# A change to a kernel

A Trainium2 kernel in raw Bass for eight cores. Each change is traced through the code before it is run; then its result is given, and at the end why.

## The inputs

From the reference program:

~~~python
kernel_name = 'mk_seq_postln_d1_jaxref_2048_55da3d'
~~~

The reference program's inputs, by name, type and shape, before any split over the cores:

~~~text
L0_attn_hidden_states: float32 [2, 8192, 2048]
L0_attn_wq_a: float32 [1536, 2048]
L0_attn_q_norm_w: float32 [1536]
L0_attn_wq_b: float32 [3072, 1536]
L0_attn_wkv_a: float32 [576, 2048]
L0_attn_kv_norm_w: float32 [512]
L0_attn_wkv_b: float32 [4096, 512]
L0_attn_wo: float32 [2048, 2048]
L0_ffn_w_gate: int8 [2048, 8192]
L0_ffn_w_up: int8 [2048, 8192]
L0_ffn_w_down: int8 [8192, 2048]
L0_ffn_s_gate: float32 [8192]
L0_ffn_s_up: float32 [8192]
L0_ffn_s_down: float32 [2048]
~~~

## The kernel

This version passes the check below. Parts that the changes do not touch are left out, as marked.

~~~python
import contextlib
import numpy as np
import ml_dtypes
import concourse.bass as bass
import concourse.mybir as mybir
from concourse.bass_utils import run_bass_kernel_spmd
F32 = mybir.dt.float32
BF16 = mybir.dt.bfloat16
I8 = mybir.dt.int8
AF = mybir.ActivationFunctionType
ALU = mybir.AluOpType
AX = mybir.AxisListType
P = 128
B = 2
S = 8192
T = 2048
H = 2048
NH = 16
QL = 1536
KVL = 512
DN = 128
DR = 64
DV = 128
DQ = DN + DR
INTER = 8192
SCALE = float(1.0 / np.sqrt(DQ))
RMS_EPS = 1e-6
LN_EPS = 1e-5
B_OFF = 50.0
N_CORES = 8
NKS = S // P
# ... lines 32 to 34 left out
class Pool:
    def __init__(self, nc):
        self.nc = nc
        self.stack = contextlib.ExitStack()
    def sb(self, name, shape, dtype):
        return self.stack.enter_context(self.nc.sbuf_tensor(name, shape, dtype))
    def ps(self, name, shape, dtype):
        return self.stack.enter_context(self.nc.psum_tensor(name, shape, dtype))
    def free(self):
        self.stack.close()
@contextlib.contextmanager
def fresh_semaphores(nc):
    before = nc.snapshot_sems()
# ... lines 48 to 50 left out
def turn(n, slots):
    return 16 * (n // slots + 1)
def declare(nc):
    d = Tensors()
    def given(name, shape, dtype):
        return nc.dram_tensor(name, shape, dtype, kind="ExternalInput").ap()
    def spilled(name, shape, dtype):
        return nc.dram_tensor(name, shape, dtype, kind="Internal").ap()
# ... lines 59 to 64 left out
    d.wkvb = given("wkvb", [NH, P, 4, 256], F32)
# ... lines 66 to 73 left out
    d.sd = given("sd", [1, H], F32)
    d.cosk = given("cosk", [P, NKS, 32], BF16)
    d.sink = given("sink", [P, NKS, 32], BF16)
    d.cosq = given("cosq", [P, NQT, NH, 32], F32)
    d.sinq = given("sinq", [P, NQT, NH, 32], F32)
    d.ident = given("ident", [P, P], F32)
    d.qfn = spilled("qfn_sp", [NH, P, T], BF16)
    d.qfp = spilled("qfp_sp", [NQT, DR, NH, P], BF16)
    d.ao = spilled("attn_sp", [NH, P, T], BF16)
    d.h1 = spilled("h1_sp", [NQT, P, H], F32)
    d.h1t = spilled("h1t_sp", [NQT, P, H], BF16)
    d.out = nc.dram_tensor("out", [T, H], F32, kind="ExternalOutput").ap()
    return d
# ... lines 87 to 138 stand in the diff
    qnw_bc = m.sb("qnw_bc", [P, QL], F32)
    qnw_row = m.sb("b_qnw", [1, QL], F32)
    wqa = m.sb("wqa_sb", [P, 16, QL], BF16)
    xw = [m.sb(f"b_xw{i}", [P, H], BF16) for i in range(3)]
# ... lines 143 to 147 left out
    ql_ps = [m.ps(f"ql_ps{i}", [P, 512], F32) for i in range(2)]
    trx_ps = [m.ps(f"trx_ps{i}", [P, 2048], BF16) for i in range(2)]
    trb_ps = m.ps("trb_ps", [P, QL], BF16)
    x_ld = [nc.alloc_semaphore(f"b_x_ld{i}") for i in range(3)]
    w_ld = nc.alloc_semaphore("b_w_ld")
# ... lines 153 to 159 left out
    s_add = nc.alloc_semaphore("b_s_add")
# ... lines 161 to 165 left out
    def pool(g):
        g.dma_start(wqa[:], d.wqa.rearrange("a p b -> p a b")).then_inc(w_ld, 16)
# ... lines 168 to 173 left out
    def pe(t):
        def x_transpose(i):
            t.wait_ge(x_ld[i % 3], turn(i, 3))
            if i >= 2:
                t.wait_ge(xcp, i - 1)
            for c in range(16):
                mm = t.transpose(trx_ps[i % 2][:, c * P:(c + 1) * P],
                                 xw[i % 3][:, c * P:(c + 1) * P], k.ident[:])
            mm.then_inc(xtr, 1)
        def q_transpose(i):
# ... lines 184 to 186 left out
            for j in range(12):
                mm = t.transpose(trb_ps[:, j * P:(j + 1) * P],
# ... lines 189 to 362 left out
    def act(sc):
        for h in range(NH):
            if h >= 2:
                sc.wait_ge(qn_st[h % 2], turn(h - 2, 2))
            for w in range(4):
                n = 4 * h + w
                sc.wait_ge(qnm, n + 1)
                sc.copy(qfnb[h % 2][:, w * 512:(w + 1) * 512], qn_ps[n % 2][:]).then_inc(qne, 1)
# ... lines 371 to 400 left out
def stage_kv(nc, d, k, kv_c, k_pe):
# ... lines 402 to 418 left out
    w_ld = nc.alloc_semaphore("a_w_ld")
# ... lines 420 to 427 left out
    sqd = nc.alloc_semaphore("a_sqd")
    lnd = nc.alloc_semaphore("a_lnd")
# ... lines 430 to 432 left out
    tok = nc.alloc_semaphore("a_tok")
# ... lines 434 to 498 left out
    def act(sc):
        def x_copy(i):
            sc.wait_ge(xtr, i + 1)
            if i >= 3:
                sc.wait_ge(kvm, i - 2)
            sc.copy(xT[i % 3][:], tr_ps[place["x", i] % 2].ap().rearrange(
                "p (c f) -> p c f", c=16)).then_inc(xcp, 1)
        x_copy(0)
        x_copy(1)
        for i in range(NKS):
            if i + 2 < NKS:
                x_copy(i + 2)
            sc.wait_ge(kvm, i + 1)
            if i >= 1:
                sc.wait_ge(scl, i)
            sc.activation(sqj[:], kv_ps[i % 2][:, 0:512], AF.Square,
                          accum_out=stat[:, 0:1]).then_inc(sqd, 1)
            sc.wait_ge(sqd, i + 1)
            sc.activation(stat[:, 1:2], stat[:, 0:1], AF.Ln,
                          bias=k.eps_r[:, 0:1], scale=1.0 / KVL).then_inc(lnd, 1)
            sc.wait_ge(lnd, i + 1)
            sc.activation(stat[:, 2:3], stat[:, 1:2], AF.Exp, scale=-0.5).then_inc(rstd, 1)
    def dve(v):
        def kv_copy(i):
            half = tr_ps[place["t", i] % 2]
            at = i * P
# ... lines 525 to 528 left out
            v.tensor_copy(k_pe[DR:P, at:at + P], half.ap()[0:DR, 4 * P:5 * P]).then_inc(tcp, 1)
        v.wait_ge(n_mm, 1)
        v.tensor_copy(kvw_bc[:], kv_ps[0][:, 0:512]).then_inc(n_cp, 1)
        for i in range(NKS):
# ... lines 533 to 542 left out
            v.tensor_scalar(tmpf[:], kv_ps[i % 2][:, 0:512], stat[:, 2:3], None,
                            ALU.mult).then_inc(scl, 1)
# ... lines 545 to 550 left out
            v.tensor_tensor(rope[3][:], pe_in[:, 1, :], cos, ALU.mult).then_inc(r_b, 1)
            v.wait_ge(scl, i + 1)
            v.tensor_tensor(kvtok[i % 2][:], tmpf[:], kvw_bc[:], ALU.mult)
# ... lines 554 to 556 left out
        kv_copy(NKS - 1)
    pool(nc.gpsimd)
    sync(nc.sync)
    pe(nc.tensor)
    act(nc.scalar)
# ... lines 562 to 879 stand in the diff
    pe(nc.tensor)
    act(nc.scalar)
    dve(nc.vector)
    nc.all_engine_barrier()
    m.free()
def stage_out(nc, d, k):
    m = Pool(nc)
    ao = m.sb("d_ao", [P, NH, T], BF16)
    wot = m.sb("wot_sb", [P, 16, H], BF16)
    xo = [m.sb(f"d_xo{i}", [P, H], F32) for i in range(2)]
# ... lines 890 to 908 left out
    lnd = nc.alloc_semaphore("d_lnd")
# ... lines 910 to 938 left out
    def pe(t):
        def transpose(i):
# ... lines 941 to 943 left out
            for c in range(16):
                mm = t.transpose(trd_ps[:, c * P:(c + 1) * P],
# ... lines 946 to 964 left out
    def act(sc):
        for i in range(NQT):
            b = i % 2
            sc.wait_ge(res, 2 * i + 2)
            if i >= 1:
                sc.wait_ge(msq, 2 * i)
                sc.wait_ge(ssq, i)
            sc.activation(sqj[:], h1b[b][:], AF.Square, accum_out=stat[:, 2:3]).then_inc(ssq, 1)
            sc.wait_ge(msq, 2 * i + 2)
            sc.activation(stat[:, 3:4], stat[:, 6:7], AF.Ln, bias=k.eps_l[:, 0:1],
                          scale=1.0 / H).then_inc(lnd, 1)
            sc.wait_ge(lnd, i + 1)
            if i >= 1:
                sc.wait_ge(h1d, i)
            sc.activation(stat[:, 4:5], stat[:, 3:4], AF.Exp, scale=-0.5).then_inc(rstd, 1)
            sc.wait_ge(h1d, i + 1)
            if i >= 2:
                sc.wait_ge(htr, i - 1)
            sc.copy(h1bf[b][:], h1b[b][:]).then_inc(cast, 1)
    def dve(v):
# ... lines 985 to 989 left out
        for i in range(NQT):
            b = i % 2
            for half in range(2):
# ... lines 993 to 998 left out
                part = slice(half * 1024, (half + 1) * 1024)
# ... lines 1000 to 1003 left out
            v.reduce_sum(stat[:, 0:1], h1b[b][:], axis=AX.X).then_inc(ssum, 1)
# ... lines 1005 to 1007 left out
            v.tensor_scalar(stat[:, 1:2], stat[:, 0:1], 1.0 / H, None, ALU.mult).then_inc(mean, 1)
            v.wait_ge(mean, i + 1)
            v.tensor_tensor(stat[:, 5:6], stat[:, 1:2], stat[:, 0:1], ALU.mult).then_inc(msq, 1)
# ... lines 1011 to 1019 left out
            v.tensor_scalar(h1b[b][:], h1b[b][:], stat[:, 4:5], None, ALU.mult).then_inc(h1d, 1)
# ... lines 1021 to 1030 left out
def stage_ffn(nc, d, k):
    NTT = T // 512
    m = Pool(nc)
# ... lines 1034 to 1039 left out
    h1r = [m.sb(f"e_h1r{i}", [P, H], F32) for i in range(2)]
    ob = [m.sb(f"e_ob{i}", [P, H], F32) for i in range(2)]
# ... lines 1042 to 1047 stand in the diff
    ht_ld = [nc.alloc_semaphore(f"e_ht_ld{i}") for i in range(2)]
    gu_ld = [nc.alloc_semaphore(f"e_gu_ld{i}") for i in range(2)]
# ... lines 1050 to 1055 stand in the diff
    dnm = nc.alloc_semaphore("e_dnm")
    scd = nc.alloc_semaphore("e_scd")
# ... lines 1058 to 1062 left out
    lnd = nc.alloc_semaphore("e_lnd")
# ... lines 1064 to 1087 left out
    def sync(s):
# ... lines 1089 to 1091 left out
                            d.h1t[tt * 4 + j].rearrange("p (c f) -> p c f", c=16)
                            ).then_inc(ht_ld[tt % 2], 16)
# ... lines 1094 to 1099 stand in the diff
            if tt + 1 < NTT:
                if tt >= 1:
                    s.wait_ge(gum, 64 * tt)
                ht_load(tt + 1)
            for pp in range(2):
                pr = tt * 2 + pp
# ... lines 1106 to 1108 left out
                for j in range(2):
                    n = pr * 2 + j
                    s.wait_ge(outd, n + 1)
                    s.dma_start(d.out[n * P:(n + 1) * P, :], ob[j][:]).then_inc(o_st[j], 16)
# ... lines 1113 to 1118 stand in the diff
                it = tt * 64 + iw
                t.wait_ge(gu_ld[it % 2], 2 * turn(it, 2))
# ... lines 1121 to 1126 left out
                for c in range(16):
                    mm = t.matmul(u_ps[it % 2][:], uw[it % 2][:, c, :], h1t[tt % 2][:, c, :],
                                  start=(c == 0), stop=(c == 15))
                mm.then_inc(gum, 1)
            for sw in range(4):
                pp = sw // 2
                n_sw = tt * 4 + sw
                for g2 in range(32):
                    n = n_sw * 32 + g2
# ... lines 1136 to 1141 stand in the diff
                        ic = g2 * 2 + i2
                        for j in range(2):
                            tok = slice((pp * 2 + j) * P, (pp * 2 + j + 1) * P)
                            t.matmul(d_ps[j][:, 0:512], fuse[:, ic, tok],
                                     wd[n % 5][:, i2, 0:512], start=(ic == 0), stop=(ic == 63))
                            mm = t.matmul(d_ps[j][:, 512:1024], fuse[:, ic, tok],
                                          wd[n % 5][:, i2, 512:1024],
                                          start=(ic == 0), stop=(ic == 63))
                    mm.then_inc(dnm, 1)
    def act(sc):
        for tt in range(NTT):
            for iw in range(64):
                it = tt * 64 + iw
                sc.wait_ge(gum, it + 1)
                if it >= 2:
                    sc.wait_ge(fsd, it - 1)
                sc.activation(silu[it % 2][:], g_ps[it % 2][:], AF.Silu,
                              scale=k.sg[:, iw:iw + 1]).then_inc(sld, 1)
            for n in range(tt * 4, tt * 4 + 4):
                sc.wait_ge(cen, n + 1)
                if n >= 1:
                    sc.wait_ge(ssq, n)
                    sc.wait_ge(lnd, n)
                sc.activation(sqj[:], oc[:], AF.Square, accum_out=stat[:, 2:3]).then_inc(ssq, 1)
                sc.wait_ge(ssq, n + 1)
                sc.activation(stat[:, 3:4], stat[:, 2:3], AF.Ln, bias=k.eps_l[:, 0:1],
                              scale=1.0 / H).then_inc(lnd, 1)
                sc.wait_ge(lnd, n + 1)
                if n >= 1:
# ... lines 1171 to 1176 stand in the diff
                v.wait_ge(sld, it + 1)
                if iw == 0 and tt >= 1:
                    v.wait_ge(dnm, 128 * tt)
                v.scalar_tensor_tensor(fuse[:, iw, :], u_ps[it % 2][:], k.su[:, iw:iw + 1],
                                       silu[it % 2][:], ALU.mult, ALU.mult).then_inc(fsd, 1)
            for pp in range(2):
                pr = tt * 2 + pp
                for oh in range(2):
                    part = slice(oh * 1024, (oh + 1) * 1024)
                    for j in range(2):
# ... lines 1187 to 1189 left out
                        if oh == 0:
# ... lines 1191 to 1197 stand in the diff
                                     h1r[j][:, part]).then_inc(dev, 1)
                for j in range(2):
# ... lines 1200 to 1203 left out
                    v.reduce_sum(stat[:, 0:1], ob[j][:], axis=AX.X).then_inc(ssum, 1)
# ... lines 1205 to 1207 left out
                    v.tensor_scalar(stat[:, 1:2], stat[:, 0:1], 1.0 / H, None,
                                    ALU.mult).then_inc(mean, 1)
# ... lines 1210 to 1217 left out
                    v.tensor_scalar(ob[j][:], oc[:], stat[:, 4:5], None,
                                    ALU.mult).then_inc(outd, 1)
# ... lines 1220 to 1226 left out
def build_program():
    nc = bass.Bass("TRN2", target_bir_lowering=False)
    d = declare(nc)
    keep = Pool(nc)
# ... lines 1231 to 1239 left out
    kv_c = kv.sb("kv_c", [P, 4, S], BF16)
    k_pe = kv.sb("k_pe", [P, S], BF16)
# ... lines 1242 to 1278 left out
    wkvb = np.stack([
        np.ascontiguousarray(
            wkv_bT[:, h * 256:(h + 1) * 256].reshape(4, P, 256).transpose(
                1, 0, 2))
        for h in range(NH)], 0)
# ... lines 1284 to 1294 left out
    ident = np.eye(P, dtype=np.float32)
# ... lines 1296 to 1310 left out
        sd=sd_r, ident=ident,
# ... lines 1312 to 1330 left out
    full = np.stack(outs, 0).reshape(B, S, H)
    return full.astype(np.float32)
~~~

## The check

Each version is built for the chip and then run in the instruction-level simulator with its race detector on. The run must end, and the outputs must be finite and agree with the reference within bounds. A version can fail by a data race, a semaphore race, a deadlock, NaN or inf, wrong values, a read of memory that it has not written, or a refusal by the build. The simulator fills memory that was never written with NaN and refuses most reads of bytes that still belong to an earlier tile. The race detector takes semaphore waits and drains, with what follows from them, as order. Queue order serves between TensorE's matmuls and transposes, except in the row-tile case below; on another engine it does not order a compute instruction's write after an earlier compute instruction's read, whatever the distance. It also counts as data races, when nothing orders them, two engines on one PSUM bank and 32-partition quadrant, reads included; two matmuls from different row tiles of one tiling mode into one bank and quadrant; and two Pool instructions in which different Q7 cores both read or both write the same 16 partitions, the cores being counted from each operand's start partition. A wait on an engine's compute instruction covers its earlier compute instructions. Most reads of SBUF or PSUM bytes last written under another tensor's name are refused, padding included.

## Change 1, to the kernel above

~~~diff
--- before.py
+++ after.py
@@ -87,52 +87,28 @@
 def constants(nc, d, keep):
     k = Tensors()
     k.ident = keep.sb("ident_bf", [P, P], BF16)
-    k.ones_bf = keep.sb("ones_bf", [P, 1], BF16)
-    k.ones_f = keep.sb("ones_f", [P, 1], F32)
     k.onesr_f = keep.sb("onesr_f", [1, P], F32)
-    k.sd_bc = keep.sb("sd_bc", [P, H], F32)
     k.sg = keep.sb("sg_sb", [P, 64], F32)
     k.su = keep.sb("su_sb", [P, 64], F32)
     k.eps_r = keep.sb("eps_r", [P, 1], F32)
     k.eps_l = keep.sb("eps_l", [P, 1], F32)
-    tmp = Pool(nc)
-    sd_row = tmp.sb("c_sd", [1, H], F32)
-    ps = tmp.ps("c_ps", [P, 512], F32)
     s_ident = nc.alloc_semaphore("k_ident")
     s_load = nc.alloc_semaphore("k_load")
-    s_ones = nc.alloc_semaphore("k_ones")
-    s_mm = nc.alloc_semaphore("k_mm")
-    s_cp = nc.alloc_semaphore("k_cp")
     def pool(g):
         g.dma_start(k.ident[:], d.ident).then_inc(s_ident, 16)
+        g.wait_ge(s_ident, 16)
     def sync(s):
-        s.dma_start(sd_row[:], d.sd).then_inc(s_load, 16)
         s.dma_start(k.sg[:], d.sg).then_inc(s_load, 16)
         s.dma_start(k.su[:], d.su).then_inc(s_load, 16)
-    def pe(t):
-        t.wait_ge(s_load, 48)
-        t.wait_ge(s_ident, 16)
-        t.wait_ge(s_ones, 1)
-        for j in range(4):
-            if j >= 1:
-                t.wait_ge(s_cp, j)
-            t.matmul(ps[:], k.onesr_f[:], sd_row[0:1, j * 512:(j + 1) * 512],
-                     start=True, stop=True).then_inc(s_mm, 1)
+        s.wait_ge(s_load, 32)
     def dve(v):
-        v.memset(k.ones_bf[:], 1.0)
-        v.memset(k.ones_f[:], 1.0)
         v.memset(k.eps_r[:], RMS_EPS)
         v.memset(k.eps_l[:], LN_EPS)
-        v.memset(k.onesr_f[:], 1.0).then_inc(s_ones, 1)
-        for j in range(4):
-            v.wait_ge(s_mm, j + 1)
-            v.tensor_copy(k.sd_bc[:, j * 512:(j + 1) * 512], ps[:]).then_inc(s_cp, 1)
+        v.memset(k.onesr_f[:], 1.0)
     pool(nc.gpsimd)
     sync(nc.sync)
-    pe(nc.tensor)
     dve(nc.vector)
     nc.all_engine_barrier()
-    tmp.free()
     return k
 def stage_q_lora(nc, d, k, q_lora):
     m = Pool(nc)
@@ -562,318 +538,429 @@
     dve(nc.vector)
     nc.all_engine_barrier()
     m.free()
+BEHIND = {
+    2: (("kf", 0), ("kf", 1)),
+    6: (("sum", 1),),
+    18: (("kf", 2), ("kf", 3)),
+    34: (("nk", 0), ("kf", 4), ("kf", 5)),
+    50: (("kf", 6), ("kf", 7)),
+    66: (("vv", 0), ("vv", 1)),
+    70: (("sum", 0),),
+    82: (("nk", 1), ("vv", 2), ("vv", 3)),
+    98: (("nq", 0), ("vv", 4), ("vv", 5)),
+    114: (("row", 0), ("vv", 6), ("vv", 7)),
+    122: (("bias", 0),),
+}
+AHEAD = (
+    ("np", 0), ("np", 1), ("kf", 0), ("kf", 1), ("kf", 2), ("kf", 3), ("nk", 0),
+    ("kf", 4), ("kf", 5), ("kf", 6), ("kf", 7), ("nk", 1), ("vv", 0), ("vv", 1), ("vv", 2),
+    ("vv", 3), ("nq", 0), ("vv", 4), ("vv", 5), ("row", 0), ("vv", 6), ("vv", 7), ("bias", 0),
+)
+NST = 2 * NKS
+RING = 3
+def tasks_behind(h, n):
+    out = []
+    for kind, i in BEHIND.get(n, ()):
+        if kind == "sum":
+            if i == 0 or h >= 1:
+                out.append((kind, h - i, i))
+        elif h + 1 < NH:
+            out.append((kind, h + 1, i))
+    return out
+def ring_turns():
+    uses = [(kind, 0, i) for kind, i in AHEAD]
+    for h in range(NH):
+        for n in range(NST):
+            uses.append(("s", h, n))
+            uses += tasks_behind(h, n)
+    uses.append(("sum", NH - 1, 1))
+    return {use: r for r, use in enumerate(uses)}
 def stage_attention(nc, d, k, kv_c, k_pe):
     HF = T // 2
-    NIT = 2 * NKS
     m = Pool(nc)
-    kf = m.sb("kf_sb", [P, S], BF16)
-    vt = m.sb("V_sb", [P, NKS, DV], BF16)
+    kf = [m.sb(f"kf{i}", [P, S], BF16) for i in range(2)]
+    vt = [m.sb(f"V{i}", [P, NKS, DV], BF16) for i in range(2)]
     qfn = [m.sb(f"qfn{i}", [P, T], BF16) for i in range(2)]
     qfp = [m.sb(f"qfp{i}", [P, T], BF16) for i in range(2)]
-    atb = m.sb("at_sb", [P, 4, HF], BF16)
-    sqb = [m.sb(f"sqb{i}", [P, 512], BF16) for i in range(2)]
-    sqp = [m.sb(f"sqp{i}", [DR, 512], BF16) for i in range(2)]
-    rb = m.sb("rb_sb", [P, HF], F32)
-    lac = m.sb("lac_sb", [P, 2, HF], F32)
-    aob = [m.sb(f"aob{i}", [P, T], BF16) for i in range(2)]
-    rl = m.sb("rl_sb", [1, HF], F32)
-    bias = m.sb("bias_sb", [P, 1], F32)
-    mstat = m.sb("mstat", [1, 8], F32)
-    kpe2 = m.sb("kpe2s", [DR, S], BF16)
+    at = m.sb("at_sb", [P, 6, HF], BF16)
+    lac = m.sb("lac_sb", [P, 2 * HF], F32)
+    lsum = m.sb("lsum_sb", [P, HF], F32)
+    avs = m.sb("avs_sb", [P, HF], F32)
+    aob = [m.sb(f"aob{i}", [P, HF], BF16) for i in range(2)]
     wkvb = [m.sb(f"wkvb{i}", [P, 4, 256], BF16) for i in range(2)]
-    scp = [m.ps(f"scp{i}", [P, HF], F32) for i in range(2)]
+    sq = m.sb("sq_sb", [P, 8 * 512], BF16)
+    ident_f = m.sb("c_ident_f", [P, P], F32)
+    ones_p = m.sb("c_ones_p", [P, P], F32)
+    ones_c = m.sb("c_ones_c", [P, 32], BF16)
+    kpm = m.sb("kpm_sb", [P, 4], F32)
+    mst = m.sb("mst_sb", [P, 4], F32)
+    mx = m.sb("mx_sb", [1, 8], F32)
+    bias = m.sb("bias_sb", [P, 2], F32)
+    scp = [m.ps(f"scp{i}", [P, HF], F32) for i in range(RING)]
     avp = m.ps("avp", [P, HF], F32)
-    lp = m.ps("lp", [P, HF], F32)
+    c_ld = nc.alloc_semaphore("c_c_ld")
+    c_set = nc.alloc_semaphore("c_c_set")
     w_ld = [nc.alloc_semaphore(f"c_w_ld{i}") for i in range(2)]
     q_ld = [nc.alloc_semaphore(f"c_q_ld{i}") for i in range(2)]
     o_st = [nc.alloc_semaphore(f"c_o_st{i}") for i in range(2)]
-    kpq = nc.alloc_semaphore("c_kpq")
-    kfm = nc.alloc_semaphore("c_kfm")
-    kfe = nc.alloc_semaphore("c_kfe")
+    full = nc.alloc_semaphore("c_full")
+    free = [nc.alloc_semaphore(f"c_free{i}") for i in range(RING)]
     sqd = nc.alloc_semaphore("c_sqd")
-    nrm = nc.alloc_semaphore("c_nrm")
-    mxa = nc.alloc_semaphore("c_mxa")
     mxd = nc.alloc_semaphore("c_mxd")
-    vvm = nc.alloc_semaphore("c_vvm")
-    vve = nc.alloc_semaphore("c_vve")
     rtd = nc.alloc_semaphore("c_rtd")
-    bsd = nc.alloc_semaphore("c_bsd")
-    scm = nc.alloc_semaphore("c_scm")
-    exd = nc.alloc_semaphore("c_exd")
     lad = nc.alloc_semaphore("c_lad")
     avm = nc.alloc_semaphore("c_avm")
     aod = nc.alloc_semaphore("c_aod")
-    lrm = nc.alloc_semaphore("c_lrm")
     rcd = nc.alloc_semaphore("c_rcd")
-    bcd = nc.alloc_semaphore("c_bcd")
-    rbd = nc.alloc_semaphore("c_rbd")
     aom = nc.alloc_semaphore("c_aom")
+    ring = ring_turns()
+    def bank(use):
+        return scp[ring[use] % RING]
+    def written(use):
+        return ring[use] + 1
+    def emptied(use):
+        return free[ring[use] % RING], ring[use] // RING + 1
+    def squared(h, i):
+        return 2 + 9 * h + i + 1
+    def added(g):
+        ps, ks = divmod(g, NKS)
+        return 32 * ps + max(ks // 2 - 1, 0) + 1
     def pool(g):
         for h in range(NH):
             if h >= 2:
-                g.wait_ge(vvm, 16 * (h - 1))
+                g.wait_ge(full, written(("vv", h - 2, 7)))
             g.dma_start(wkvb[h % 2][:], d.wkvb[h]).then_inc(w_ld[h % 2], 16)
     def sync(s):
         def q_load(h):
             b = h % 2
             if h >= 2:
-                s.wait_ge(scm, (h - 1) * NIT)
-                s.wait_ge(sqd, 20 * (h - 1))
+                s.wait_ge(full, written(("s", h - 2, NST - 1)))
             s.dma_start(qfn[b][:], d.qfn[h]).then_inc(q_ld[b], 16)
             s.dma_start(qfp[b].ap()[0:DR].rearrange("p (n f) -> p n f", f=P),
                         d.qfp[:, :, h, :].rearrange("n p f -> p n f")).then_inc(q_ld[b], 16)
             s.dma_start(qfp[b].ap()[DR:P].rearrange("p (n f) -> p n f", f=P),
                         d.qfp[:, :, h, :].rearrange("n p f -> p n f")).then_inc(q_ld[b], 16)
-        def o_store(h):
-            s.wait_ge(aom, 2 * h + 2)
-            s.dma_start(d.ao[h], aob[h % 2][:]).then_inc(o_st[h % 2], 16)
+        def o_store(h, qh):
+            s.wait_ge(aom, 2 * h + qh + 1)
+            s.dma_start(d.ao[h][:, qh * HF:(qh + 1) * HF], aob[qh][:]).then_inc(o_st[qh], 16)
+        s.dma_start(ident_f[:], d.ident).then_inc(c_ld, 16)
         q_load(0)
+        q_load(1)
         for h in range(NH):
-            if h + 1 < NH:
+            if h >= 1:
+                o_store(h - 1, 1)
+            if h >= 1 and h + 1 < NH:
                 q_load(h + 1)
+            o_store(h, 0)
+        o_store(NH - 1, 1)
+        for b in range(2):
+            s.wait_ge(o_st[b], 16 * NH)
+    def pe(t):
+        def room(use):
+            r = ring[use]
+            if r >= RING:
+                t.wait_ge(free[r % RING], r // RING)
+        def key_part(h, i):
+            room(("kf", h, i))
+            if i == 0:
+                t.wait_ge(w_ld[h % 2], turn(h, 2))
+            for half in range(2):
+                at0 = i * 1024 + half * 512
+                for c in range(4):
+                    mm = t.matmul(bank(("kf", h, i))[:, half * 512:(half + 1) * 512],
+                                  wkvb[h % 2][:, c, 0:DN], kv_c[:, c, at0:at0 + 512],
+                                  start=(c == 0), stop=(c == 3))
+            mm.then_inc(full, 1)
+        def value_part(h, i):
+            room(("vv", h, i))
+            for sl in range(8):
+                at0 = (i * 8 + sl) * P
+                for c in range(4):
+                    mm = t.matmul(bank(("vv", h, i))[:, sl * P:(sl + 1) * P],
+                                  kv_c[:, c, at0:at0 + P], wkvb[h % 2][:, c, DN:256],
+                                  start=(c == 0), stop=(c == 3))
+            mm.then_inc(full, 1)
+        def norms_rope(i):
+            room(("np", 0, i))
+            t.wait_ge(c_set, 1)
+            t.wait_ge(sqd, i + 1)
+            for half in range(2):
+                for g in range(4):
+                    at0 = (half * 4 + g) * 512
+                    mm = t.matmul(bank(("np", 0, i))[32 * g:32 * g + 32, half * 512:(half + 1) * 512],
+                                  ones_c[0:DR, :], sq[0:DR, at0:at0 + 512],
+                                  start=True, stop=True, tile_position=(0, 32 * g))
+            mm.then_inc(full, 1)
+        def norms_keys(h, i):
+            room(("nk", h, i))
+            t.wait_ge(sqd, squared(h, 4 * i + 3))
+            for half in range(2):
+                for g in range(4):
+                    at0 = (half * 4 + g) * 512
+                    mm = t.matmul(bank(("nk", h, i))[32 * g:32 * g + 32, half * 512:(half + 1) * 512],
+                                  ones_c[:], sq[:, at0:at0 + 512],
+                                  start=True, stop=True, tile_position=(0, 32 * g))
+            mm.then_inc(full, 1)
+        def norms_queries(h):
+            room(("nq", h, 0))
+            t.wait_ge(sqd, squared(h, 8))
+            for g in range(4):
+                t.matmul(bank(("nq", h, 0))[32 * g:32 * g + 32, 0:512], ones_c[:],
+                         sq[:, g * 512:(g + 1) * 512],
+                         start=True, stop=False, tile_position=(0, 32 * g))
+            for g in range(4):
+                mm = t.matmul(bank(("nq", h, 0))[32 * g:32 * g + 32, 0:512], ones_c[0:DR, :],
+                              sq[0:DR, 2048 + g * 512:2048 + (g + 1) * 512],
+                              start=False, stop=True, tile_position=(0, 32 * g))
+            mm.then_inc(full, 1)
+        def norms_row(h):
+            room(("row", h, 0))
+            t.wait_ge(c_ld, 16)
+            t.wait_ge(mxd, 2 * h + 1)
+            t.wait_ge(*emptied(("nq", h, 0)))
+            t.matmul(bank(("row", h, 0))[0:1, 0:P], mst[:, 3:4], ident_f[:], start=True, stop=True)
+            t.matmul(bank(("row", h, 0))[0:1, P:2 * P], mst[:, 2:3], ident_f[:],
+                     start=True, stop=True).then_inc(full, 1)
+        def bound(h):
+            room(("bias", h, 0))
+            t.wait_ge(rtd, 2 * h + 2)
+            t.matmul(bank(("bias", h, 0))[:, 0:1], k.onesr_f[:], mx[0:1, 4:5],
+                     start=True, stop=True).then_inc(full, 1)
+        def row_sums(h, qh):
+            room(("sum", h, qh))
+            t.wait_ge(lad, 32 * (2 * h + qh + 1))
+            for o in (0, 512):
+                mm = t.matmul(bank(("sum", h, qh))[:, o:o + 512], ones_p[:], lsum[:, o:o + 512],
+                              start=True, stop=True)
+            mm.then_inc(full, 1)
+        def task(kind, h, i):
+            if kind == "kf":
+                key_part(h, i)
+            elif kind == "vv":
+                value_part(h, i)
+            elif kind == "np":
+                norms_rope(i)
+            elif kind == "nk":
+                norms_keys(h, i)
+            elif kind == "nq":
+                norms_queries(h)
+            elif kind == "row":
+                norms_row(h)
+            elif kind == "bias":
+                bound(h)
+            else:
+                row_sums(h, i)
+        def scores(h, n):
+            qh, ks = divmod(n, NKS)
+            q0, b, use = qh * HF, h % 2, ("s", h, n)
+            for o in (0, 512):
+                t.matmul(bank(use)[:, o:o + 512], kf[b][:, ks * P:(ks + 1) * P],
+                         qfn[b][:, q0 + o:q0 + o + 512], start=True, stop=False)
+            t.matmul(bank(use)[:, 0:512], k_pe[0:DR, ks * P:(ks + 1) * P],
+                     qfp[b][0:DR, q0:q0 + 512],
+                     start=False, stop=True, tile_position=(0, 0))
+            t.matmul(bank(use)[:, 512:1024], k_pe[DR:P, ks * P:(ks + 1) * P],
+                     qfp[b][DR:P, q0 + 512:q0 + 1024],
+                     start=False, stop=True, tile_position=(DR, 0)).then_inc(full, 1)
+        def weighted(g):
+            h, ks, ps = g // NST, g % NKS, g // NKS
+            t.wait_ge(*emptied(("s", h, g % NST)))
+            if ks == 0 and ps >= 1:
+                t.wait_ge(aod, ps)
+            for o in (0, 512):
+                mm = t.matmul(avp[:, o:o + 512], vt[h % 2][:, ks, :], at[:, g % 6, o:o + 512],
+                              start=(ks == 0), stop=(ks == NKS - 1))
+            if ks == NKS - 1:
+                mm.then_inc(avm, 1)
+        def step(h, n):
+            g = h * NST + n
+            room(("s", h, n))
+            scores(h, n)
+            if g >= 3:
+                weighted(g - 3)
+        for kind, i in AHEAD:
+            task(kind, 0, i)
+        for h in range(NH):
+            for n in range(NST):
+                if n == 0:
+                    t.wait_ge(q_ld[h % 2], 48 * (h // 2 + 1))
+                    t.wait_ge(*emptied(("vv", h, 7)))
+                step(h, n)
+                for kind, to, i in tasks_behind(h, n):
+                    task(kind, to, i)
+        for g in range(NH * NST - 3, NH * NST):
+            weighted(g)
+        row_sums(NH - 1, 1)
+    def act(sc):
+        def evict(kind, h, i):
+            use = (kind, h, i)
+            sc.wait_ge(full, written(use))
+            if kind == "kf":
+                sc.copy(kf[h % 2][:, i * 1024:(i + 1) * 1024], bank(use)[:]).then_inc(emptied(use)[0], 1)
+            else:
+                sc.copy(vt[h % 2][:, i * 8:(i + 1) * 8, :], bank(use).ap().rearrange(
+                    "p (sl f) -> p sl f", sl=8)).then_inc(emptied(use)[0], 1)
+        def root(h):
+            sc.wait_ge(mxd, 2 * h + 2)
+            sc.activation(mx[:, 3:4], mx[:, 2:3], AF.Ln, scale=1.0404).then_inc(rtd, 1)
+            sc.wait_ge(rtd, 2 * h + 1)
+            sc.activation(mx[:, 4:5], mx[:, 3:4], AF.Exp, scale=0.5).then_inc(rtd, 1)
+        def reciprocal(h, qh):
+            use = ("sum", h, qh)
+            ps = 2 * h + qh
+            sc.wait_ge(full, written(use))
+            sc.activation(lsum[:], bank(use)[:], AF.Ln).then_inc(emptied(use)[0], 1)
+            sc.wait_ge(*emptied(use))
+            sc.activation(lsum[:], lsum[:], AF.Exp, scale=-1.0).then_inc(rcd, 1)
+        def step(h, n):
+            use, g = ("s", h, n), h * NST + n
+            sc.wait_ge(full, written(use))
+            if n == 0:
+                sc.wait_ge(*emptied(("bias", h, 0)))
+            if g >= 6:
+                sc.wait_ge(lad, added(g - 6))
+            sc.activation(at[:, g % 6, :], bank(use)[:], AF.Exp, bias=bias[:, h % 2:h % 2 + 1],
+                          scale=SCALE).then_inc(emptied(use)[0], 1)
+        for kind, i in AHEAD:
+            if kind in ("kf", "vv"):
+                evict(kind, 0, i)
+        root(0)
+        for h in range(NH):
+            for n in range(NST):
+                step(h, n)
+                for kind, to, i in tasks_behind(h, n):
+                    if kind in ("kf", "vv"):
+                        evict(kind, to, i)
+                    elif kind == "sum":
+                        reciprocal(to, i)
+                if n == 119 and h + 1 < NH:
+                    root(h + 1)
+        reciprocal(NH - 1, 1)
+    def dve(v):
+        def squares_rope(i):
+            if i >= 1:
+                v.wait_ge(full, written(("np", 0, i - 1)))
+            part = k_pe[0:DR, i * 4096:(i + 1) * 4096]
+            v.tensor_tensor(sq[0:DR, :], part, part, ALU.mult).then_inc(sqd, 1)
+        def squares_keys(h, i):
+            v.wait_ge(*emptied(("kf", h, i)))
+            if i == 0:
+                v.wait_ge(full, written(("nq", h - 1, 0) if h >= 1 else ("np", 0, 1)))
+            if i == 4:
+                v.wait_ge(full, written(("nk", h, 0)))
+            part = kf[h % 2][:, i * 1024:(i + 1) * 1024]
+            v.tensor_tensor(sq[:, (i % 4) * 1024:(i % 4 + 1) * 1024], part, part,
+                            ALU.mult).then_inc(sqd, 1)
+        def squares_queries(h):
+            v.wait_ge(full, written(("nk", h, 1)))
+            v.wait_ge(q_ld[h % 2], 48 * (h // 2 + 1))
+            v.tensor_tensor(sq[:, 0:T], qfn[h % 2][:], qfn[h % 2][:], ALU.mult)
+            v.tensor_tensor(sq[0:DR, T:2 * T], qfp[h % 2][0:DR, :], qfp[h % 2][0:DR, :],
+                            ALU.mult).then_inc(sqd, 1)
+        def most_rope(i):
+            use = ("np", 0, i)
+            v.wait_ge(full, written(use))
+            v.reduce_max(kpm[:, i:i + 1], bank(use)[:], axis=AX.X).then_inc(emptied(use)[0], 1)
+        def most_keys(h, i):
+            use = ("nk", h, i)
+            v.wait_ge(full, written(use))
+            v.reduce_max(mst[:, i:i + 1], bank(use)[:], axis=AX.X).then_inc(emptied(use)[0], 1)
+            if i == 1:
+                v.wait_ge(*emptied(use))
+                v.scalar_tensor_tensor(mst[:, 3:4], mst[:, 0:1], mst[:, 1:2], kpm[:, 2:3],
+                                       ALU.max, ALU.add).then_inc(mxd, 1)
+        def most_queries(h):
+            use = ("nq", h, 0)
+            v.wait_ge(full, written(use))
+            v.reduce_max(mst[:, 2:3], bank(use)[:, 0:512], axis=AX.X).then_inc(emptied(use)[0], 1)
+        def most_row(h):
+            use = ("row", h, 0)
+            v.wait_ge(full, written(use))
+            v.reduce_max(mx[:, 0:2], bank(use).ap()[0:1, 0:2 * P].rearrange(
+                "p (two f) -> p two f", two=2), axis=AX.X).then_inc(emptied(use)[0], 1)
+            v.wait_ge(*emptied(use))
+            v.tensor_tensor(mx[:, 2:3], mx[:, 0:1], mx[:, 1:2], ALU.mult).then_inc(mxd, 1)
+        def bound(h):
+            use = ("bias", h, 0)
+            v.wait_ge(full, written(use))
+            v.tensor_scalar(bias[:, h % 2:h % 2 + 1], bank(use)[:, 0:1], -SCALE, B_OFF,
+                            ALU.mult, ALU.add).then_inc(emptied(use)[0], 1)
+        def add_pair(h, n):
+            g = h * NST + n
+            ps, ks = divmod(g, NKS)
+            if ks == 1:
+                return
+            v.wait_ge(*emptied(("s", h, n)))
+            pair = at.ap()[:, (g - 1) % 6:(g - 1) % 6 + 2, :].rearrange("p two f -> p (two f)")
+            if ks == 3:
+                first = at.ap()[:, (g - 3) % 6:(g - 3) % 6 + 2, :].rearrange("p two f -> p (two f)")
+                if ps >= 1:
+                    v.wait_ge(lad, 32 * ps)
+                v.tensor_tensor(lac[:], first, pair, ALU.add).then_inc(lad, 1)
+            else:
+                v.wait_ge(lad, added(g) - 1)
+                v.tensor_tensor(lac[:], lac[:], pair, ALU.add).then_inc(lad, 1)
+        def close_pass(h, qh):
+            ps = 2 * h + qh
+            v.wait_ge(avm, ps + 1)
+            if ps >= 1:
+                v.wait_ge(aom, ps)
+            v.tensor_copy(avs[:], avp[:]).then_inc(aod, 1)
+            v.wait_ge(lad, 32 * ps + 31)
+            v.tensor_tensor(lsum[:], lac[:, 0:HF], lac[:, HF:2 * HF], ALU.add).then_inc(lad, 1)
+        def out_scale(h, qh):
+            ps = 2 * h + qh
+            v.wait_ge(rcd, ps + 1)
+            v.wait_ge(aod, ps + 1)
             if h >= 1:
-                o_store(h - 1)
-        o_store(NH - 1)
-        for b in range(2):
-            s.wait_ge(o_st[b], 16 * (NH // 2))
-    def pe(t):
-        def norm_k(h, tc):
-            t.wait_ge(sqd, 20 * h + tc + 1)
-            if h + tc >= 1:
-                t.wait_ge(mxd, 21 * h + tc)
-            if tc == 0 and h >= 1:
-                t.wait_ge(rbd, 2 * h - 1)
-            t.matmul(lp[0:1, 0:512], k.ones_bf[:], sqb[tc % 2][:], start=True, stop=False)
-            t.matmul(lp[0:1, 0:512], k.ones_bf[0:DR, :], kpe2[:, tc * 512:(tc + 1) * 512],
-                     start=False, stop=True).then_inc(nrm, 1)
-        def row_sum(h, qh, dst):
-            ph = 2 * h + qh
-            t.wait_ge(lad, (ph + 1) * NKS)
-            t.wait_ge(bsd, h + 1)
-            if qh == 1:
-                t.wait_ge(aod, ph + 1)
-            elif ph >= 1:
-                t.wait_ge(rbd, ph)
-            for o in (0, 512):
-                mm = t.matmul(dst[0:1, o:o + 512], k.ones_f[:], lac[:, qh, o:o + 512],
-                              start=True, stop=True)
-            mm.then_inc(lrm, 1)
-        def row_spread(h, qh, dst):
-            ph = 2 * h + qh
-            t.wait_ge(rcd, 2 * (ph + 1))
-            for o in (0, 512):
-                mm = t.matmul(dst[:, o:o + 512], k.onesr_f[:], rl[0:1, o:o + 512],
-                              start=True, stop=True)
-            mm.then_inc(bcd, 1)
+                v.wait_ge(o_st[qh], 16 * h)
+            v.tensor_tensor(aob[qh][:], avs[:], lsum[:], ALU.mult).then_inc(aom, 1)
+        v.memset(ones_p[:], 1.0)
+        v.memset(ones_c[:], 1.0).then_inc(c_set, 1)
+        squares_rope(0)
+        most_rope(0)
+        squares_rope(1)
+        most_rope(1)
+        v.wait_ge(*emptied(("np", 0, 1)))
+        v.tensor_max(kpm[:, 2:3], kpm[:, 0:1], kpm[:, 1:2]).then_inc(c_set, 1)
+        v.wait_ge(c_set, 2)
+        for i in range(4):
+            squares_keys(0, i)
+        most_keys(0, 0)
+        for i in range(4, 8):
+            squares_keys(0, i)
+        most_keys(0, 1)
+        squares_queries(0)
+        most_queries(0)
+        most_row(0)
+        bound(0)
         for h in range(NH):
-            b = h % 2
-            t.wait_ge(w_ld[b], turn(h, 2))
-            for tc in range(16):
-                n = 16 * h + tc
-                if tc == 1 and h >= 1:
-                    row_sum(h - 1, 1, avp)
-                if tc == 4 and h >= 1:
-                    row_spread(h - 1, 1, avp)
-                if n >= 2:
-                    t.wait_ge(kfe, n - 1)
-                if tc < 2 and h >= 1:
-                    t.wait_ge(exd, NIT * h)
-                for c in range(4):
-                    mm = t.matmul(scp[tc % 2][:, 0:512], wkvb[b][:, c, 0:DN],
-                                  kv_c[:, c, tc * 512:(tc + 1) * 512],
-                                  start=(c == 0), stop=(c == 3))
-                mm.then_inc(kfm, 1)
-                if tc >= 1:
-                    norm_k(h, tc - 1)
-            norm_k(h, 15)
-            for vg in range(16):
-                n = 16 * h + vg
-                if n >= 2:
-                    t.wait_ge(vve, n - 1)
-                if vg < 2:
-                    t.wait_ge(kfe, 16 * h + 16)
-                for sl in range(4):
-                    for c in range(4):
-                        mm = t.matmul(scp[vg % 2][:, sl * P:(sl + 1) * P],
-                                      kv_c[:, c, (vg * 4 + sl) * P:(vg * 4 + sl + 1) * P],
-                                      wkvb[b][:, c, DN:256], start=(c == 0), stop=(c == 3))
-                mm.then_inc(vvm, 1)
-            for qc in range(4):
-                t.wait_ge(sqd, 20 * h + 17 + qc)
-                t.wait_ge(mxd, 21 * h + 16 + qc)
-                t.matmul(lp[0:1, 0:512], k.ones_bf[:], sqb[qc % 2][:], start=True, stop=False)
-                t.matmul(lp[0:1, 0:512], k.ones_bf[0:DR, :], sqp[qc % 2][:],
-                         start=False, stop=True).then_inc(nrm, 1)
-            t.wait_ge(rtd, h + 1)
-            t.wait_ge(mxd, 21 * h + 21)
-            t.matmul(lp[:, 0:1], k.onesr_f[:], mstat[0:1, 5:6],
-                     start=True, stop=True).then_inc(nrm, 1)
-            for j in range(NIT + 2):
-                if j < NIT:
-                    qh, ks = divmod(j, NKS)
-                    q0 = qh * HF
-                    n = h * NIT + j
-                    if n >= 2:
-                        t.wait_ge(exd, n - 1)
-                    if j < 2:
-                        t.wait_ge(vve, 16 * h + 16)
-                    for o in (0, 512):
-                        t.matmul(scp[n % 2][:, o:o + 512], kf[:, ks * P:(ks + 1) * P],
-                                 qfn[b][:, q0 + o:q0 + o + 512], start=True, stop=False)
-                    t.matmul(scp[n % 2][:, 0:512], k_pe[0:DR, ks * P:(ks + 1) * P],
-                             qfp[b][0:DR, q0:q0 + 512],
-                             start=False, stop=True, tile_position=(0, 0))
-                    t.matmul(scp[n % 2][:, 512:1024], k_pe[DR:P, ks * P:(ks + 1) * P],
-                             qfp[b][DR:P, q0 + 512:q0 + 1024],
-                             start=False, stop=True, tile_position=(DR, 0)).then_inc(scm, 1)
-                if j >= 2:
-                    qh, ks = divmod(j - 2, NKS)
-                    n = h * NIT + j - 2
-                    t.wait_ge(exd, n + 1)
-                    if ks == 0 and n >= 1:
-                        t.wait_ge(aod, 2 * h + qh)
-                        if qh == 0:
-                            t.wait_ge(rbd, 2 * h)
-                    for o in (0, 512):
-                        mm = t.matmul(avp[:, o:o + 512], vt[:, ks, :], atb[:, n % 4, o:o + 512],
-                                      start=(ks == 0), stop=(ks == NKS - 1))
-                    if ks == NKS - 1:
-                        mm.then_inc(avm, 1)
-                if j == NKS + 3:
-                    row_sum(h, 0, lp)
-                if j == NKS + 5:
-                    row_spread(h, 0, lp)
-        row_sum(NH - 1, 1, avp)
-        row_spread(NH - 1, 1, avp)
-    def act(sc):
-        def row_recip(h, qh, dst):
-            ph = 2 * h + qh
-            sc.wait_ge(lrm, ph + 1)
-            if ph >= 1:
-                sc.wait_ge(bcd, ph)
-            sc.activation(rl[:], dst[0:1, 0:HF], AF.Ln).then_inc(rcd, 1)
-            sc.wait_ge(rcd, 2 * ph + 1)
-            sc.activation(rl[:], rl[0:1, 0:HF], AF.Exp, scale=-1.0).then_inc(rcd, 1)
-        def row_copy(h, qh, dst):
-            ph = 2 * h + qh
-            sc.wait_ge(bcd, ph + 1)
-            if ph >= 1:
-                sc.wait_ge(aom, ph)
-            sc.copy(rb[:], dst[:, 0:HF]).then_inc(rbd, 1)
-        for h in range(NH):
-            for tc in range(16):
-                n = 16 * h + tc
-                if tc == 1 and h >= 1:
-                    row_recip(h - 1, 1, avp)
-                if tc == 4 and h >= 1:
-                    row_copy(h - 1, 1, avp)
-                sc.wait_ge(kfm, n + 1)
-                if tc < 2 and h >= 1:
-                    sc.wait_ge(scm, NIT * h)
-                sc.copy(kf[:, tc * 512:(tc + 1) * 512], scp[tc % 2][:, 0:512]).then_inc(kfe, 1)
-            sc.wait_ge(mxd, 21 * h + 21)
-            sc.activation(mstat[:, 5:6], mstat[:, 4:5], AF.Sqrt, scale=1.0404).then_inc(rtd, 1)
-            for j in range(NIT):
-                n = h * NIT + j
-                sc.wait_ge(scm, n + 1)
-                if j == 0:
-                    sc.wait_ge(bsd, h + 1)
-                if n >= 4:
-                    sc.wait_ge(lad, n - 3)
-                sc.activation(atb[:, n % 4, :], scp[n % 2][:], AF.Exp,
-                              bias=bias[:, 0:1], scale=SCALE).then_inc(exd, 1)
-                if j == NKS + 3:
-                    row_recip(h, 0, lp)
-                if j == NKS + 5:
-                    row_copy(h, 0, lp)
-        row_recip(NH - 1, 1, avp)
-        row_copy(NH - 1, 1, avp)
-    def dve(v):
-        def max_k(h, tc):
-            v.wait_ge(nrm, 21 * h + tc + 1)
-            if h + tc >= 1:
-                v.wait_ge(mxd, 21 * h + tc)
-            if tc == 0:
-                v.reduce_max(mstat[:, 0:1], lp[0:1, 0:512], axis=AX.X).then_inc(mxd, 1)
-            else:
-                v.reduce_max(mstat[:, 1:2], lp[0:1, 0:512], axis=AX.X).then_inc(mxa, 1)
-                v.wait_ge(mxa, 18 * h + tc)
-                v.tensor_max(mstat[:, 0:1], mstat[:, 0:1], mstat[:, 1:2]).then_inc(mxd, 1)
-        def out_copy(h, qh):
-            ph = 2 * h + qh
-            v.wait_ge(avm, ph + 1)
-            if h >= 2 and qh == 0:
-                v.wait_ge(o_st[h % 2], turn(h - 2, 2))
-            v.tensor_copy(aob[h % 2][:, qh * HF:(qh + 1) * HF], avp[:]).then_inc(aod, 1)
-        def out_scale(h, qh):
-            ph = 2 * h + qh
-            v.wait_ge(rbd, ph + 1)
-            v.wait_ge(aod, ph + 1)
-            half = aob[h % 2][:, qh * HF:(qh + 1) * HF]
-            v.tensor_tensor(half, half, rb[:], ALU.mult).then_inc(aom, 1)
-        for tc in range(16):
-            part = k_pe[0:DR, tc * 512:(tc + 1) * 512]
-            v.tensor_tensor(kpe2[:, tc * 512:(tc + 1) * 512], part, part,
-                            ALU.mult).then_inc(kpq, 1)
-        v.wait_ge(kpq, 16)
-        for h in range(NH):
-            b = h % 2
-            for tc in range(16):
-                if tc == 4 and h >= 1:
+            for n in range(NST):
+                if n % 2:
+                    add_pair(h, n)
+                if n == 63:
+                    close_pass(h, 0)
+                if n == 75:
+                    out_scale(h, 0)
+                if n == 127:
+                    close_pass(h, 1)
+                if n == 11 and h >= 1:
                     out_scale(h - 1, 1)
-                v.wait_ge(kfe, 16 * h + tc + 1)
-                if tc >= 2:
-                    v.wait_ge(nrm, 21 * h + tc - 1)
-                elif h >= 1:
-                    v.wait_ge(nrm, 21 * h)
-                part = kf[:, tc * 512:(tc + 1) * 512]
-                v.tensor_tensor(sqb[tc % 2][:], part, part, ALU.mult).then_inc(sqd, 1)
-                if tc >= 1:
-                    max_k(h, tc - 1)
-            max_k(h, 15)
-            for vg in range(16):
-                v.wait_ge(vvm, 16 * h + vg + 1)
-                v.tensor_copy(vt[:, vg * 4:(vg + 1) * 4, :],
-                              scp[vg % 2].ap()[:, 0:512].rearrange(
-                                  "p (sl f) -> p sl f", sl=4)).then_inc(vve, 1)
-            v.wait_ge(q_ld[b], 48 * (h // 2 + 1))
-            for qc in range(4):
-                v.wait_ge(nrm, 21 * h + 16 + max(qc - 1, 0))
-                pn = qfn[b][:, qc * 512:(qc + 1) * 512]
-                pp = qfp[b][0:DR, qc * 512:(qc + 1) * 512]
-                v.tensor_tensor(sqb[qc % 2][:], pn, pn, ALU.mult)
-                v.tensor_tensor(sqp[qc % 2][:], pp, pp, ALU.mult).then_inc(sqd, 1)
-                v.wait_ge(nrm, 21 * h + 17 + qc)
-                v.wait_ge(mxd, 21 * h + 16 + qc)
-                if qc == 0:
-                    v.reduce_max(mstat[:, 2:3], lp[0:1, 0:512], axis=AX.X).then_inc(mxd, 1)
-                else:
-                    v.reduce_max(mstat[:, 3:4], lp[0:1, 0:512], axis=AX.X).then_inc(mxa, 1)
-                    v.wait_ge(mxa, 18 * h + 15 + qc)
-                    v.tensor_max(mstat[:, 2:3], mstat[:, 2:3], mstat[:, 3:4]).then_inc(mxd, 1)
-            v.wait_ge(mxd, 21 * h + 20)
-            v.tensor_tensor(mstat[:, 4:5], mstat[:, 0:1], mstat[:, 2:3], ALU.mult).then_inc(mxd, 1)
-            if h >= 1:
-                v.wait_ge(exd, NIT * h)
-            v.wait_ge(nrm, 21 * h + 21)
-            v.tensor_scalar(bias[:], lp[:, 0:1], -SCALE, B_OFF, ALU.mult, ALU.add).then_inc(bsd, 1)
-            for j in range(NIT):
-                qh, ks = divmod(j, NKS)
-                n = h * NIT + j
-                ph = 2 * h + qh
-                v.wait_ge(exd, n + 1)
-                if ks == 0:
-                    if ph >= 2:
-                        v.wait_ge(lrm, ph - 1)
-                    v.tensor_copy(lac[:, qh, :], atb[:, n % 4, :]).then_inc(lad, 1)
-                else:
-                    v.wait_ge(lad, n)
-                    v.tensor_tensor(lac[:, qh, :], lac[:, qh, :], atb[:, n % 4, :],
-                                    ALU.add).then_inc(lad, 1)
-                if ks == NKS - 1:
-                    out_copy(h, qh)
-                if j == NKS + 3:
-                    out_scale(h, 0)
+                if h + 1 < NH:
+                    if n in (5, 21, 37, 53):
+                        i = (n - 5) // 8
+                        squares_keys(h + 1, i)
+                        squares_keys(h + 1, i + 1)
+                    if n in (33, 81):
+                        most_keys(h + 1, n // 64)
+                    if n == 85:
+                        squares_queries(h + 1)
+                    if n == 97:
+                        most_queries(h + 1)
+                    if n == 113:
+                        most_row(h + 1)
+                    if n == 121:
+                        bound(h + 1)
         out_scale(NH - 1, 1)
     pool(nc.gpsimd)
     sync(nc.sync)
@@ -1042,6 +1129,8 @@
     oc = m.sb("e_oc", [P, H], F32)
     stat = m.sb("e_stat", [P, 8], F32)
     sqj = m.sb("e_sqj", [P, H], BF16)
+    sd_bc = m.sb("sd_bc", [P, H], F32)
+    sd_row = m.sb("e_sd", [1, H], F32)
     g_ps = [m.ps(f"e_g{i}", [P, 512], F32) for i in range(2)]
     u_ps = [m.ps(f"e_u{i}", [P, 512], F32) for i in range(2)]
     d_ps = [m.ps(f"e_d{i}", [P, 1024], F32) for i in range(2)]
@@ -1050,6 +1139,9 @@
     wd_ld = [nc.alloc_semaphore(f"e_wd_ld{i}") for i in range(5)]
     hr_ld = [nc.alloc_semaphore(f"e_hr_ld{i}") for i in range(2)]
     o_st = [nc.alloc_semaphore(f"e_o_st{i}") for i in range(2)]
+    sd_ld = nc.alloc_semaphore("e_sd_ld")
+    sd_mm = nc.alloc_semaphore("e_sd_mm")
+    sd_cp = nc.alloc_semaphore("e_sd_cp")
     gum = nc.alloc_semaphore("e_gum")
     sld = nc.alloc_semaphore("e_sld")
     fsd = nc.alloc_semaphore("e_fsd")
@@ -1094,6 +1186,7 @@
         def hr_load(pr):
             for j in range(2):
                 s.dma_start(h1r[j][:], d.h1[2 * pr + j]).then_inc(hr_ld[j], 16)
+        s.dma_start(sd_row[:], d.sd).then_inc(sd_ld, 16)
         ht_load(0)
         hr_load(0)
         for tt in range(NTT):
@@ -1113,6 +1206,11 @@
         for j in range(2):
             s.wait_ge(o_st[j], 16 * (NQT // 2))
     def pe(t):
+        t.wait_ge(sd_ld, 16)
+        for o in range(4):
+            mm = t.matmul(d_ps[o // 2][:, (o % 2) * 512:(o % 2 + 1) * 512], k.onesr_f[:],
+                          sd_row[0:1, o * 512:(o + 1) * 512], start=True, stop=True)
+        mm.then_inc(sd_mm, 1)
         for tt in range(NTT):
             t.wait_ge(ht_ld[tt % 2], 64 * (tt // 2 + 1))
             for iw in range(64):
@@ -1136,6 +1234,8 @@
                     if sw == 0:
                         t.wait_ge(fsd, tt * 64 + g2 * 2 + 2)
                     t.wait_ge(wd_ld[n % 5], turn(n, 5))
+                    if n == 0:
+                        t.wait_ge(sd_cp, 1)
                     if g2 == 0 and n_sw >= 1:
                         t.wait_ge(dev, 2 * n_sw)
                     for i2 in range(2):
@@ -1171,6 +1271,10 @@
                     sc.wait_ge(outd, n)
                 sc.activation(stat[:, 4:5], stat[:, 3:4], AF.Exp, scale=-0.5).then_inc(rstd, 1)
     def dve(v):
+        v.wait_ge(sd_mm, 1)
+        v.tensor_copy(sd_bc[:, 0:1024], d_ps[0][:])
+        v.tensor_copy(sd_bc[:, 1024:2048], d_ps[1][:]).then_inc(sd_cp, 1)
+        v.wait_ge(sd_cp, 1)
         for tt in range(NTT):
             for iw in range(64):
                 it = tt * 64 + iw
@@ -1191,7 +1295,7 @@
                             v.wait_ge(hr_ld[j], 16 * (pr + 1))
                             if pr >= 1:
                                 v.wait_ge(o_st[j], 16 * pr)
-                        v.scalar_tensor_tensor(ob[j][:, part], d_ps[j][:], 1.0, k.sd_bc[:, part],
+                        v.scalar_tensor_tensor(ob[j][:, part], d_ps[j][:], 1.0, sd_bc[:, part],
                                                ALU.mult, ALU.mult).then_inc(scd, 1)
                         v.wait_ge(scd, 4 * pr + 2 * oh + j + 1)
                         v.tensor_add(ob[j][:, part], ob[j][:, part],
~~~

### Trace

1. Hunks, in order.
 - `constants`: drops `ones_bf`, `ones_f`, `sd_bc`, its PE loop, and `s_ones`, `s_mm`, `s_cp`. Pool and sync now wait for their own DMAs.
 - `BEHIND`, `AHEAD`, `ring_turns`: a static order of uses over three PSUM buffers.
 - `stage_attention`: rewritten. `kf`, `vt` are doubled, `at` has 6 slots, sums go through `lsum`, and new semaphores `full` and `free[0..2]` appear.
 - FFN: `sd_bc`, `sd_row` become local, with `sd_ld`, `sd_mm`, `sd_cp`. PE and DVE get a prologue through `d_ps`.

2. Constants. The three DVE memsets now have no increment. Does anything order them before `eps_r` is read? `nc.all_engine_barrier()` follows, and the stage ends in view also use it as the only separator before `m.free()`. Its body is not printed; that it drains each engine is an assumption. DMA counts: `s_load` gets 2×16 and is waited at 32. Readers of `k.ones_bf` in omitted lines cannot be seen.

3. Space, attention, bytes per partition.
 - `kv_c` 65536 and `k_pe` 16384: 81920.
 - `kf` 32768, `vt` 32768, `qfn` 8192, `qfp` 8192, `at` 12288, `lac` 8192, `lsum` 4096, `avs` 4096, `aob` 4096, `wkvb` 4096, `sq` 8192: 126976.
 - `ident_f` 512, `ones_p` 512, `ones_c` 64, small ones 72: 1160.
 - Kept constants 256+512+256+256+8 = 1288.
 - Total 211344. The Trainium skill's SBUF page gives about 208 KiB usable. It fits by about 1,500, with padding of a few small tensors inside that; other live tensors in omitted lines are not visible.
 - PSUM: 3×2 banks plus `avp` 2 = 8, exactly full.

4. Ring order against PE order. `AHEAD` gives np 0,1; kf0..3 2..5; nk0 6; kf4..7 7..10; nk1 11; vv0..3 12..15; nq 16; vv4,5 17,18; row 19; vv6,7 20,21; bias 22; the first score 23. PE issues exactly this, then scores followed by `tasks_behind`, then `row_sums(NH - 1, 1)`. Each task increments `full` once, so `written` = r+1 matches.

5. Can two engines' increments of one `free[i]` meet one wait? Use r+3 is written only after `t.wait_ge(free[r % RING], r // RING)`, and its release follows that write. So the ACT and DVE releases on a slot are chained. For r=3, the wait is free[0]≥1, met by `most_rope(0)` only.

6. Start-up deadlock? np0 waits `c_set` 1 and `sqd` 1; DVE's `squares_rope(1)` waits np0, and np1 waits `sqd` 2. kf1 needs np0's release. nk0 waits squared(0,3) = 6, which is two rope squares plus four. `squares_keys(0,4)` waits nk0, already issued. nq waits 11, after `squares_queries`. row waits `mxd` 1 and nq's release. bias waits `rtd` 2, from `root(0)`, which ACT reaches after evicting vv7 (r=21, issued before). It flows.

7. A middle trip, head h preparing h+1. DVE at n=33 waits nk0, which PE issues after score 34. Can score 34 be reached? Its room is s31, and nk0's room is s32. ACT at 32 needs added(26), the add at n=27. The same holds at 81 with nk1 after 82 (added(74), done at 75), 97 with nq after 98, and 113 with row after 114. At 121 DVE waits bias, which PE issues after 122; it needs `root` (ACT after 119), which needs `mxd` from 113. `add_pair` runs before the task in each trip, so the exps in between are not starved.

8. `at` slots. Exp g overwrites slot g%6. DVE: added(g-6) for ks=44 is 32·ps+22, and the add at ks=45 is the 22nd (ks=3 is the first), covering 44 and 45. Value 31 is ks=63 and 32 is `close_pass`. PE: weighted(g-6) was issued behind score g-3, so `full` of score g covers it. Pairs begin at even slots, so `(g-1)%6+2` never exceeds 6.

9. `lac` and `lsum`. At ks=3 `v.wait_ge(lad, 32 * ps)` orders the overwrite after the `close_pass` read. `lsum` goes from DVE (`lad`) to PE, from `full` to the ACT Ln, then Exp behind `emptied(use)`, then DVE on `rcd`. The next `lsum` write waits `aom` ps, as does `avs`. `avp`: the first product of a pass waits `aod` ps; `close_pass` waits `avm`, set in PE step +2 of the next pass, before any wait on that close. Sum (h,1) is behind step 6, and its lad 32·(2h+2) comes from DVE n=127, whose `avm` came at step 2.

10. Same-engine overwrites, which queue order does not cover on DVE. `mst` 0,1 are read by the STT of head h and rewritten for h+1; between them stand PE's `mxd` 2h+1 wait and DVE's wait on row. `mx` 0:2 is separated by mxd → root → rtd → bias → `full`. `mx[:, 3:4]` and `[:, 4:5]` follow the same loop. `bias` column (h+1)%2 was last read by exps of head h-1, and DVE has since waited for s(h,121).

11. `kf` and `vt` overwrite by ACT: head h+1 parts go over head h-1. Scores of h-1 precede kf(h+1) in PE. The last weighted of h-1 is in step (h,2), before vv at 66. DVE's squares of h-1 precede nk(h-1). PE's first read waits `emptied(("vv", h, 7))`, covering all earlier ACT copies.

12. `sq`: part 0 waits the preceding nq (or np1), part 4 waits nk0, queries wait nk1. The nq squares put one increment on the second op, which covers the first.

13. Norm matmuls. Output rows 32g..32g+31, `tile_position=(0, 32 * g)`, both operands start at partition 0. Does nq's K=128 then K=64 accumulation break? `start=True` clears only quadrant g of that bank, by the PSUM page's zero region, so the four open groups are independent. Both tiles sit at row 0, so they are not two row tiles of one mode. np and nk fill all 128×1024, so reduce_max reads nothing unwritten. In scores the two row halves hit different banks.

14. Values. max|kn|²+max|kr|² is never below the old bound, so the exponent stays bounded and the offset cancels in normalising. exp(0.5 ln) replaces Sqrt. `lac` halves add even and odd keys, and the all-ones matmul spreads the total.

15. Loads and stores. `q_load(h+1)` waits s(h-1,127), after both `q_ld` consumers of that buffer. wkvb h waits vv(h-2,7). `out_scale(h,qh)` waits 16·h on `o_st[qh]`, which is h stores. Sync's order never holds back `q_load(h+1)` beyond n=11 of head h, and DVE needs it at 85.

16. FFN prologue. PE writes `d_ps` 0 and 1 (4 banks) and increments `sd_mm`; DVE's second copy raises `sd_cp`, covering the first. PE waits it at n=0 before the first `d_ps` accumulation, and DVE waits before reading `sd_bc`. `onesr_f` lies behind the barrier.

17. Weighing. No fault was found. The riskiest new access is ACT's exp overwriting an `at` slot still being summed; `sc.wait_ge(lad, added(g - 6))` closes it. What remains is the tight SBUF total, the barrier's unseen drain and the builder's view of 64×32 tiles. The forecast is a pass.

Verdict before the run: it passes the check (chance of passing: 80 in 100).

### Result

The version passed the check. It also gave the right result on a Trainium2 chip.

## Why change 1 passed

A near version failed with a data race:

~~~text
PsumBankConflict: PSUM bank conflict (core 0): PE WRITE(scp1) and the earlier DVE READ(scp1) both use PSUM bank 2, partitions 0-31, and nothing orders them: the earlier instruction is DVE instruction #911 and engine PE is only synchronized with DVE instructions through #910.
Prior Instruction I-39443 : DVE TensorScalarPtr out=[dt.float32@bias_sb_set:[[2, 128], [1, 1]]] in=[dt.float32@scp1_set:[[1024, 128], [1, 1]], -0.07216878364870323, 50] op0=AluOpType.mult reverse0=False op1=AluOpType.add reverse1=False apply_transpose=False is_tensor_scalar_addr=False is_scalar_tensor_tensor=False is_tensor_tensor_scan=False negate_second_output=False  update:S[c_bsd]++1
[cut]
~~~

From that version to this one (the hunks that bear on the fault; 4 others are left out):

~~~diff
--- before.py
+++ after.py
@@ -820,5 +817,5 @@
             sc.wait_ge(full, written(use))
             if n == 0:
-                sc.wait_ge(bsd, h + 1)
+                sc.wait_ge(*emptied(("bias", h, 0)))
             if g >= 6:
                 sc.wait_ge(lad, added(g - 6))
@@ -881,14 +878,12 @@
             v.wait_ge(full, written(use))
             v.reduce_max(mx[:, 0:2], bank(use).ap()[0:1, 0:2 * P].rearrange(
-                "p (two f) -> p two f", two=2), axis=AX.X).then_inc(mxd, 1)
-            v.wait_ge(mxd, 3 * h + 2)
+                "p (two f) -> p two f", two=2), axis=AX.X).then_inc(emptied(use)[0], 1)
+            v.wait_ge(*emptied(use))
             v.tensor_tensor(mx[:, 2:3], mx[:, 0:1], mx[:, 1:2], ALU.mult).then_inc(mxd, 1)
-            v.sem_inc(emptied(use)[0], 1)
         def bound(h):
             use = ("bias", h, 0)
             v.wait_ge(full, written(use))
             v.tensor_scalar(bias[:, h % 2:h % 2 + 1], bank(use)[:, 0:1], -SCALE, B_OFF,
-                            ALU.mult, ALU.add).then_inc(bsd, 1)
-            v.sem_inc(emptied(use)[0], 1)
+                            ALU.mult, ALU.add).then_inc(emptied(use)[0], 1)
         def add_pair(h, n):
             g = h * NST + n
~~~

The easiest place to break is the handover of a ring bank after DVE has read it. Bias takes ring use 22, and 22 % 3 = 1, so it is read from `scp1`. PE's next use of that buffer is use 25, score (0,2), whose `room` waits for `free[1]` to reach 8.

Here `bound` puts `.then_inc(emptied(use)[0], 1)` on the `tensor_scalar` that reads the bank, so count 8 means the read has finished. In the near version that instruction carried `.then_inc(bsd, 1)`, and a separate `v.sem_inc(emptied(use)[0], 1)` released the bank.

The message fits. DVE #911 is that `TensorScalarPtr`, with `update:S[c_bsd]++1`; PE is synchronized only through #910. The PE write is likely that score at head 0; the message names neither the score nor the head.

The deciding rule comes from the message and from the Trainium skill's PSUM page: a release must ride on the engine instruction that reads the bank or on a later compute instruction of that engine, or stand behind a wait or an explicit drain that covers the read, since a separate sequencer increment alone is no completion signal. `most_row` had the same `v.sem_inc`, but its PSUM read was already covered by `v.wait_ge(mxd, 3 * h + 2)`.

With `bsd` gone, ACT's first exp waits `emptied(("bias", h, 0))`, the same increment, so the bias value is ordered too.

The trace in hindsight. The forecast was right. Step 5 carried it: each ring use waits for the release three uses earlier. But it said only that a release follows its write; it did not check that every release is attached to the instruction that reads the bank, which is where the near version failed. Step 17 named the `at` slots as riskiest instead.

No step's conclusion is found false, but step 5 misstates one line. In `room`, `r` is the number of the use that waits, so use r+3 waits for `free[r % RING]` to reach r // RING + 1, not r // RING; the step's own example, r=3 and free[0]≥1, reads it correctly. The sums in steps 3, 4, 7 and 8 recount as stated.

Step 2 assumed the barrier's unprinted body drains the engines, and step 3 left other live tensors unseen. The pass settles the SBUF fit and the 64×32 tiles for the build, and the chip run gave the right result.

To carry over. Where PSUM buffers are recycled through counting semaphores, check for each release that the increment sits on the instruction that last reads the bank or on a later compute instruction of that engine, or that a completion wait on that read or an explicit drain precedes a standalone increment.
